# Block A: split of the angle stage into two software-pipelined halves across the Scalar, Vector and GpSimd engines

A Trainium2 kernel in raw Bass, reviewed for correctness before it was run.

## The reference

~~~python
import numpy as np
import jax
import jax.numpy as jnp
def _softmax(x, axis=-1):
    return jax.nn.softmax(x, axis=axis)
def _gelu(x):
    return jax.nn.gelu(x, approximate=True)
def _silu(x):
    return jax.nn.silu(x)
def _sigmoid(x):
    return jax.nn.sigmoid(x)
def _layernorm(x, axis=-1, eps=1e-05):
    m = jnp.mean(x, axis=axis, keepdims=True)
    v = jnp.var(x, axis=axis, keepdims=True)
    return (x - m) / jnp.sqrt(v + eps)
def _scatter_add(tgt, idx, src, axis=0):
    return tgt.at[idx].add(src)
def _segment_sum(src, seg, n):
    return jax.ops.segment_sum(src, seg, n)
kernel_name = 'mk_vit_tower_d1_tok_img2048_r4_ff6c5d'
def setup_inputs(seed: int=0):
    np.random.seed(seed)
    _w = jnp.asarray
    def _rec_inputs():
        import jax
        import jax.numpy as jnp
        _rk = jax.random.key(seed)
        x = -0.00286756 + 0.998052 * jax.random.normal(jax.random.fold_in(_rk, 1), (16, 192, 64, 2), jnp.float32)
        return x
    x = _rec_inputs()
    def _L0_tok_setup():
        import jax, jax.numpy as jnp
        import numpy as np
        H = 192
        N = 64
        CH = 1
        NSSM = 192
        L_VAL = 512
        key = jax.random.key(seed)
        k_dt, k_C = jax.random.split(key, 2)
        log_dt = np.log(0.001) + jax.random.uniform(k_dt, (H,), dtype=jnp.float32) * (np.log(0.1) - np.log(0.001))
        B_ri = jnp.concatenate([jnp.ones((NSSM, N, 1), jnp.float32), jnp.zeros((NSSM, N, 1), jnp.float32)], axis=-1)
        inv_A_real = jnp.full((NSSM, N), np.log(0.5), dtype=jnp.float32)
        A_imag = jnp.tile(np.pi * jnp.arange(N, dtype=jnp.float32)[None, :], (NSSM, 1))
        C_ri = jax.random.normal(k_C, (CH, H, N, 2), dtype=jnp.float32)
        return {'log_dt': log_dt, 'B_ri': B_ri, 'inv_A_real': inv_A_real, 'A_imag': A_imag, 'C_ri': C_ri, 'L': L_VAL}
    _L0_tok_all = _L0_tok_setup()
    _L0_tok_in = {k: v for k, v in _L0_tok_all.items() if k in ('log_dt', 'B_ri', 'inv_A_real', 'A_imag')}
    del _L0_tok_all
    def _L0_attn_setup():
        import jax, jax.numpy as jnp
        import numpy as np
        H = 8
        DK = 64
        DV = 128
        EPS = 1e-05
        ROPE_BASE = 10000.0
        def _rope(x):
            B, T, h, d = x.shape
            inv_freq = 1.0 / ROPE_BASE ** (jnp.arange(0, d, 2, dtype=jnp.float32) / d)
            t = jnp.arange(T, dtype=jnp.float32)
            freqs = t[:, None] * inv_freq[None, :]
            cos = jnp.cos(freqs)[None, :, None, :]
            sin = jnp.sin(freqs)[None, :, None, :]
            x1, x2 = (x[..., :d // 2], x[..., d // 2:])
            return jnp.concatenate([x1 * cos - x2 * sin, x2 * cos + x1 * sin], axis=-1)
        key = jax.random.key(seed)
        ks = jax.random.split(key, 7)
        hidden = 512
        B, T = (2, 512)
        w = 0.02
        return {'hidden_states': jax.random.normal(ks[0], (B, T, hidden), jnp.float32), 'Wq': jax.random.normal(ks[1], (hidden, H * DK), jnp.float32) * w, 'Wk': jax.random.normal(ks[2], (hidden, H * DK), jnp.float32) * w, 'Wv': jax.random.normal(ks[3], (hidden, H * DV), jnp.float32) * w, 'Wg': jax.random.normal(ks[4], (hidden, H * DV), jnp.float32) * w, 'Wo': jax.random.normal(ks[5], (H * DV, hidden), jnp.float32) * w, 'g_norm_weight': jnp.ones((DV,), jnp.float32)}
    _L0_attn_all = _L0_attn_setup()
    _L0_attn_in = {k: v for k, v in _L0_attn_all.items() if k in ('Wq', 'Wk', 'Wv', 'Wg', 'Wo', 'g_norm_weight')}
    del _L0_attn_all
    def _L0_ffn_setup():
        import jax, jax.numpy as jnp
        import numpy as np
        import math
        N_EMBD = 512
        N_HEAD = 16
        HEAD_DIM = N_EMBD // N_HEAD
        B, T = (2, 512)
        key = jax.random.key(seed)
        k1, k2, k3 = jax.random.split(key, 3)
        x = jax.random.normal(k1, (B, T, N_EMBD), dtype=jnp.float32)
        W_gate = jax.random.normal(k2, (N_HEAD, N_EMBD), dtype=jnp.float32) * 0.02
        W_qkv = jax.random.normal(k3, (3 * N_EMBD, N_EMBD), dtype=jnp.float32) * 0.02
        return {'x': x, 'W_gate': W_gate, 'W_qkv': W_qkv}
    _L0_ffn_all = _L0_ffn_setup()
    _L0_ffn_in = {k: v for k, v in _L0_ffn_all.items() if k in ('W_gate', 'W_qkv')}
    del _L0_ffn_all
    return {'x': x, 'L0_tok_log_dt': _L0_tok_in['log_dt'], 'L0_tok_B_ri': _L0_tok_in['B_ri'], 'L0_tok_inv_A_real': _L0_tok_in['inv_A_real'], 'L0_tok_A_imag': _L0_tok_in['A_imag'], 'L0_attn_Wq': _L0_attn_in['Wq'], 'L0_attn_Wk': _L0_attn_in['Wk'], 'L0_attn_Wv': _L0_attn_in['Wv'], 'L0_attn_Wg': _L0_attn_in['Wg'], 'L0_attn_Wo': _L0_attn_in['Wo'], 'L0_attn_g_norm_weight': _L0_attn_in['g_norm_weight'], 'L0_ffn_W_gate': _L0_ffn_in['W_gate'], 'L0_ffn_W_qkv': _L0_ffn_in['W_qkv']}
def reference(x, L0_tok_log_dt, L0_tok_B_ri, L0_tok_inv_A_real, L0_tok_A_imag, L0_attn_Wq, L0_attn_Wk, L0_attn_Wv, L0_attn_Wg, L0_attn_Wo, L0_attn_g_norm_weight, L0_ffn_W_gate, L0_ffn_W_qkv):
    import jax
    import jax.numpy as jnp
    def _L0_tok_ref(log_dt, B_ri, inv_A_real, A_imag, C_ri, L):
        import jax, jax.numpy as jnp
        import numpy as np
        H = 192
        N = 64
        CH = 1
        NSSM = 192
        L_VAL = 512
        dt = jnp.exp(log_dt)
        A = -jnp.exp(inv_A_real) + 1j * A_imag
        rep = H // A.shape[0]
        A = jnp.tile(A, (rep, 1))
        B = B_ri[..., 0] + 1j * B_ri[..., 1]
        B = jnp.tile(B, (rep, 1))[None]
        C = C_ri[..., 0] + 1j * C_ri[..., 1]
        C = (B[:, None, :, :] * C).reshape(-1, H, N)
        dtA = A * dt[:, None]
        C = C * (jnp.exp(dtA) - 1.0) / A
        ell = jnp.arange(L, dtype=jnp.float32)
        V = jnp.exp(dtA[:, :, None] * ell)
        K = 2.0 * jnp.einsum('chn,hnl->chl', C, V).real
        return K.astype(jnp.float32)
    def _L0_attn_ref(hidden_states, Wq, Wk, Wv, Wg, Wo, g_norm_weight):
        import jax, jax.numpy as jnp
        import numpy as np
        H = 8
        DK = 64
        DV = 128
        EPS = 1e-05
        ROPE_BASE = 10000.0
        def _rope(x):
            B, T, h, d = x.shape
            inv_freq = 1.0 / ROPE_BASE ** (jnp.arange(0, d, 2, dtype=jnp.float32) / d)
            t = jnp.arange(T, dtype=jnp.float32)
            freqs = t[:, None] * inv_freq[None, :]
            cos = jnp.cos(freqs)[None, :, None, :]
            sin = jnp.sin(freqs)[None, :, None, :]
            x1, x2 = (x[..., :d // 2], x[..., d // 2:])
            return jnp.concatenate([x1 * cos - x2 * sin, x2 * cos + x1 * sin], axis=-1)
        B, T, _ = hidden_states.shape
        q = (hidden_states @ Wq).reshape(B, T, H, DK)
        k = (hidden_states @ Wk).reshape(B, T, H, DK)
        v = (hidden_states @ Wv).reshape(B, T, H, DV)
        g = (hidden_states @ Wg).reshape(B, T, H, DV)
        q = _rope(q)
        k = _rope(k)
        gamma = 1.0 - jnp.exp2(-5.0 - jnp.arange(H, dtype=jnp.float32))
        idx = jnp.arange(T)
        diff = idx[:, None] - idx[None, :]
        causal = diff >= 0
        log2g = jnp.log2(gamma)[:, None, None]
        D = jnp.where(causal[None], jnp.exp2(log2g * jnp.where(causal, diff, 0)[None]), 0.0)
        scale = DK ** (-0.5)
        scores = jnp.einsum('bihd,bjhd->bhij', q * scale, k) * D[None]
        o = jnp.einsum('bhij,bjhd->bihd', scores, v)
        rms = jax.lax.rsqrt(jnp.mean(o * o, axis=-1, keepdims=True) + EPS)
        o = o * rms * g_norm_weight
        o = o * (g * jax.nn.sigmoid(g))
        return o.reshape(B, T, H * DV) @ Wo
    def _L0_ffn_ref(x, W_gate, W_qkv):
        import jax, jax.numpy as jnp
        import numpy as np
        import math
        N_EMBD = 512
        N_HEAD = 16
        HEAD_DIM = N_EMBD // N_HEAD
        B, T = (2, 512)
        Bb, Tt, C = x.shape
        H, hd = (N_HEAD, HEAD_DIM)
        gating = jax.nn.softmax(x @ W_gate.T, axis=-1)
        idx = jnp.argmax(gating, axis=-1)
        indicator = jax.nn.one_hot(idx, H, dtype=gating.dtype)
        top1_val = jnp.max(gating, axis=-1, keepdims=True)
        gating_top1 = indicator * top1_val
        qkv = x @ W_qkv.T
        q, k, v = jnp.split(qkv, 3, axis=-1)
        k = k.reshape(Bb, Tt, H, hd)
        v = v.reshape(Bb, Tt, H, hd)
        k_shared = jnp.einsum('bth,bthd->btd', indicator, k)
        v_shared = jnp.einsum('bth,bthd->btd', gating_top1, v)
        q = q.reshape(Bb, Tt, H, hd).transpose(0, 2, 1, 3)
        att = jnp.einsum('bhqd,bkd->bhqk', q, k_shared) * (1.0 / math.sqrt(hd))
        causal = jnp.tril(jnp.ones((Tt, Tt), dtype=bool))
        att = jnp.where(causal[None, None, :, :], att, -jnp.inf)
        att = jax.nn.softmax(att, axis=-1)
        y = jnp.einsum('bhqk,bkd->bhqd', att, v_shared)
        y = y.transpose(0, 2, 1, 3).reshape(Bb, Tt, C)
        return y
    h = _L0_tok_ref(L0_tok_log_dt, L0_tok_B_ri, L0_tok_inv_A_real, L0_tok_A_imag, x, 512)
    h = h + _L0_attn_ref(_layernorm(h, axis=-1), L0_attn_Wq, L0_attn_Wk, L0_attn_Wv, L0_attn_Wg, L0_attn_Wo, L0_attn_g_norm_weight)
    h = h + _L0_ffn_ref(_layernorm(h, axis=-1), L0_ffn_W_gate, L0_ffn_W_qkv)
    return h
_drawn_inputs = setup_inputs
def setup_inputs(seed=0):
    import zlib
    import numpy as np
    out = dict(_drawn_inputs(seed))
    spreads = {'L0_tok_inv_A_real': (-0.6931471824645996, 0.2), 'L0_attn_g_norm_weight': (1.0, 0.2)}
    factors = {}
    for name, (base, spread) in spreads.items():
        noise = np.random.default_rng([zlib.crc32(name.encode()), seed]).standard_normal(out[name].shape)
        drawn = base * np.exp(spread * noise) if base else spread * noise
        out[name] = jnp.asarray(drawn.astype(out[name].dtype))
    for name, factor in factors.items():
        out[name] = (out[name] * factor).astype(out[name].dtype)
    return out
~~~

## The kernel before

This version passed the check below.

Parts that the change does not touch are left out, as marked.

~~~python
from contextlib import ExitStack
import numpy as np
import concourse.bass as bass
from concourse import mybir
F32 = mybir.dt.float32
F32R = mybir.dt.float32r
BF16 = mybir.dt.bfloat16
ALU = mybir.AluOpType
ACT = mybir.ActivationFunctionType
AX = mybir.AxisListType.X
P = 128
BATCH, T, D = 16, 192, 512
NS = 64
PAIRS = BATCH // 2
TP = 2 * T
NT = TP // P
KC = D // P
EPS = 1e-5
HCH = 16
NCH = T // HCH
HALF = HCH // 2
NB0, NB1, NA = 16, 8, 4
NL = NB0 + NB1 + NA
AC = NA * BATCH
RH, RK, RV = 8, 64, 128
HG = RH // 2
BLOCKS = [(0, 0), (0, 1), (1, 1), (1, 2), (2, 2)]
NBLK = len(BLOCKS)
FH, FD = 16, 32
VW = FD + 1
PI = float(np.pi)
INV_2PI = float(np.float32(1.0 / (2.0 * np.pi)))
ROUND = float(1.5 * 2 ** 23)
# ... lines 34 to 36 left out
SCALE_F = float(FD) ** -0.5
class Signal:
    def __init__(self, sem, per, step=1):
        self.sem, self.per, self.step = sem, per, step
    def prime(self, eng):
        eng.sem_inc(self.sem, self.per * self.step + 1)
    def at(self, i, k):
        return i * (self.per * self.step) + ((self.per + k) * self.step + 1)
class Chain:
    def __init__(self, eng, signal, i):
        self.eng, self.counts, self.i, self.n = eng, signal, i, 0
    def then(self, instruction):
        self.n += 1
        instruction.then_inc(self.counts.sem, 1)
        self.eng.wait_ge(self.counts.sem, self.counts.at(self.i, self.n))
    def done(self):
        assert self.n == self.counts.per, (self.n, self.counts.per)
def bcast(ap, axis, n):
    v = ap.unsqueeze(axis)
    shape = list(v.shape)
    shape[axis] = n
    return v.broadcast_to(shape)
def block_a(nc, sem, sb, psum, hT, d):
    prm = sb("params", [P, 5, T])
# ... lines 61 to 66 left out
    dr = sb("dr", [P, T])
    tmp = sb("tmp_a", [P, 20, T])
    g4 = sb("g4", [P, 4, T])
    cin = sb("cin", [P, 2, 2, HCH, BATCH])
    ang = sb("ang", [P, 2, HCH, NL])
    turn = sb("turn", [P, 2, HCH, NL])
    red = sb("red", [P, 2, HCH, NL])
    absr = sb("absr", [P, 2, HCH, NL])
    dec = sb("dec", [P, 2, HCH, NL])
    mag = sb("mag", [P, 2, HCH, NL])
    sn = sb("sn", [P, 2, HCH, NL])
    cs = sb("cs", [P, 2, HCH, NL])
    msn = sb("msn", [P, 2, HCH, NL])
    mcs = sb("mcs", [P, 2, HCH, NL])
    p0 = sb("p0", [P, 2, HCH, NB0])
    q0 = sb("q0", [P, 2, HCH, NB0])
    xy = sb("xy", [P, 2, 2, HCH, NA])
    xyt = sb("xyt", [P, 4, HCH, NA])
    pc = sb("pc", [P, 2, 2, HALF, NB1, NB0])
    qs = sb("qs_a", [P, 2, 2, HALF, NB1, NB0])
    mt = sb("mt", [P, 2, HALF, NA, BATCH])
    m = sb("m", [P, 2, 2, HALF, NA, BATCH])
    param_in = sem("param_in")
    c_in = [Signal(sem(f"c_in{q}"), 1, 16) for q in range(2)]
    par_act = sem("par_act")
    par_dve = sem("par_dve")
    reduced = Signal(sem("angle_reduced"), 2)
    ang_chain = Signal(sem("angle_chain"), 14)
    decayed = Signal(sem("decay_ready"), 2)
    trig = Signal(sem("trig_ready"), 2)
    trig_step = Signal(sem("trig_step"), 2)
    scaled = Signal(sem("trig_scaled"), 2)
    basis = Signal(sem("basis_ready"), 2)
    xy_ready = Signal(sem("xy_ready"), 2)
    pool_chain = Signal(sem("pool_chain_a"), 6)
    v_ready = Signal(sem("v_ready"), 4)
    m_ready = Signal(sem("m_ready"), 4)
    summed = Signal(sem("k_summed"), 4)
    evac = Signal(sem("k_evacuated"), 4)
    ITERS = NCH // 2
    def chunks(eng, angles, build):
        angles(0, 0)
        with eng.Fori(0, ITERS - 1) as i:
            angles(i, 1)
            build(i, 0)
            angles(i + 1, 0)
            build(i, 1)
        angles(ITERS - 1, 1)
        build(ITERS - 1, 0)
        build(ITERS - 1, 1)
    def h0(i, q):
        return i * (2 * HCH) + q * HCH
    with nc.Block() as block:
        @block.sync
        def _(sp):
            for s in c_in:
                s.prime(sp)
            sp.dma_start(prm[:, :, :], d["params"]).then_inc(param_in, 16)
            sp.dma_start(cst[:, :], d["consts_a"]).then_inc(param_in, 16)
            def load(i, q):
                sp.wait_ge(m_ready.sem, m_ready.at(i - 1, 2 * q + 2))
                sp.dma_start(cin[:, q], d["c"][bass.ds(i * 2 + q, 1)].rearrange("o p f -> (o p) f")
                             ).then_inc(c_in[q].sem, 16)
            with sp.Fori(0, ITERS) as i:
                load(i, 0)
                load(i, 1)
        @block.scalar
        def _(act):
            for s in (trig, trig_step, basis, evac):
                s.prime(act)
            act.wait_ge(param_in, 32)
            nc.scalar.activation(ex[:, :, :], prm[:, 0:2, :], ACT.Exp).then_inc(par_act, 1)
            act.wait_ge(par_dve, 2)
            nc.scalar.activation(tmp[:, 0, :], dr[:, :], ACT.Tanh, scale=0.5).then_inc(par_act, 1)
            act.wait_ge(par_dve, 8)
            nc.scalar.activation(tmp[:, 1, :], tmp[:, 5, :], ACT.Sin, scale=0.5).then_inc(par_act, 1)
            nc.scalar.activation(tmp[:, 2, :], tmp[:, 5, :], ACT.Sin, scale=-0.5, bias=half_pi).then_inc(par_act, 1)
            def angles(i, q):
                act.wait_ge(reduced.sem, reduced.at(i, q + 1))
                act.wait_ge(scaled.sem, scaled.at(i - 1, q + 1))
                nc.scalar.activation(absr[:, q], red[:, q], ACT.Abs).then_inc(trig_step.sem, 1)
                nc.scalar.activation(sn[:, q], red[:, q], ACT.Sin)
                act.wait_ge(trig_step.sem, trig_step.at(i, q + 1))
                nc.scalar.activation(cs[:, q], absr[:, q], ACT.Sin, scale=-1.0, bias=half_pi)
                act.wait_ge(decayed.sem, decayed.at(i, q + 1))
                nc.scalar.activation(mag[:, q], dec[:, q], ACT.Exp).then_inc(trig.sem, 1)
                act.wait_ge(scaled.sem, scaled.at(i, q + 1))
                act.wait_ge(v_ready.sem, v_ready.at(i - 1, 2 * q + 2))
                lo, hi = slice(0, NS), slice(NS, P)
                nc.scalar.activation(p0[lo, q], mcs[lo, q, :, 0:NB0], ACT.Copy)
                nc.scalar.activation(p0[hi, q], msn[hi, q, :, 0:NB0], ACT.Copy)
                nc.scalar.activation(q0[lo, q], msn[lo, q, :, 0:NB0], ACT.Copy, scale=-1.0)
                nc.scalar.activation(q0[hi, q], mcs[hi, q, :, 0:NB0], ACT.Copy).then_inc(basis.sem, 1)
            def build(i, q):
                for f in range(2):
                    act.wait_ge(summed.sem, summed.at(i, 2 * q + f + 1))
                    nc.scalar.activation(hT[:, :, bass.ds(h0(i, q) + f * HALF, HALF)].rearrange("p x h -> p h x"),
                                         psum[:, 2 * q + f, :].rearrange("p (h x) -> p h x", h=HALF),
                                         ACT.Copy).then_inc(evac.sem, 1)
            chunks(act, angles, build)
        @block.vector
        def _(dve):
            for s in (reduced, ang_chain, scaled, v_ready):
                s.prime(dve)
            n = [0]
            def step(instruction):
                n[0] += 1
                instruction.then_inc(par_dve, 1)
                dve.wait_ge(par_dve, n[0])
            V = nc.vector
            a, dt = ex[:, 1, :], ex[:, 0, :]
            aim, br, bi = prm[:, 2, :], prm[:, 3, :], prm[:, 4, :]
            tn, sh, ch = tmp[:, 0, :], tmp[:, 1, :], tmp[:, 2, :]
            t = lambda k: tmp[:, k, :]
            dve.wait_ge(par_act, 1)
            step(V.tensor_tensor(w[:, :], aim, dt, ALU.mult))
            step(V.scalar_tensor_tensor(dr[:, :], a, -1.0, dt, ALU.mult, ALU.mult))
            step(V.tensor_scalar(t(3), w[:, :], INV_2PI, ROUND, ALU.mult, ALU.add))
            step(V.tensor_scalar(t(4), t(3), ROUND, None, ALU.subtract))
            step(V.scalar_tensor_tensor(t(6), t(4), -C1, w[:, :], ALU.mult, ALU.add))
            step(V.scalar_tensor_tensor(t(7), t(4), -C2, t(6), ALU.mult, ALU.add))
            step(V.scalar_tensor_tensor(t(8), t(4), -C3, t(7), ALU.mult, ALU.add))
            step(V.tensor_scalar(t(5), t(8), PI, -PI, ALU.min, ALU.max))
            step(V.tensor_tensor(t(9), a, a, ALU.mult))
            step(V.tensor_tensor(t(10), aim, aim, ALU.mult))
            step(V.tensor_tensor(t(11), t(9), t(10), ALU.add))
            step(V.reciprocal(t(9), t(11)))
            step(V.tensor_scalar(t(10), t(9), 2.0, None, ALU.mult))
            dve.wait_ge(par_act, 2)
            step(V.tensor_scalar(t(11), tn, -1.0, 1.0, ALU.mult, ALU.add))
            step(V.reciprocal(t(12), t(11)))
            step(V.scalar_tensor_tensor(t(13), tn, 2.0, t(12), ALU.mult, ALU.mult))
            dve.wait_ge(par_act, 4)
            step(V.scalar_tensor_tensor(t(14), sh, -2.0, sh, ALU.mult, ALU.mult))
            step(V.scalar_tensor_tensor(t(15), sh, 2.0, ch, ALU.mult, ALU.mult))
            step(V.scalar_tensor_tensor(t(16), t(14), 1.0, t(13), ALU.add, ALU.mult))
            step(V.tensor_tensor(t(17), t(16), t(14), ALU.add))
            step(V.scalar_tensor_tensor(t(18), t(13), 1.0, t(15), ALU.add, ALU.mult))
            step(V.tensor_tensor(t(3), br, t(17), ALU.mult))
            step(V.tensor_tensor(t(4), bi, t(18), ALU.mult))
            step(V.tensor_tensor(t(6), t(3), t(4), ALU.subtract))
            step(V.tensor_tensor(t(3), br, t(18), ALU.mult))
            step(V.tensor_tensor(t(4), bi, t(17), ALU.mult))
            step(V.tensor_tensor(t(7), t(3), t(4), ALU.add))
            step(V.tensor_tensor(t(3), t(6), a, ALU.mult))
            step(V.tensor_tensor(t(4), t(7), aim, ALU.mult))
            step(V.tensor_tensor(t(8), t(3), t(4), ALU.subtract))
            step(V.tensor_tensor(g4[:, 2, :], t(8), t(10), ALU.mult))
            step(V.tensor_tensor(t(3), t(6), aim, ALU.mult))
            step(V.tensor_tensor(t(4), t(7), a, ALU.mult))
            step(V.tensor_tensor(t(8), t(3), t(4), ALU.add))
            step(V.tensor_tensor(g4[:, 3, :], t(8), t(10), ALU.mult))
            step(V.tensor_scalar(g4[:, 0, :], g4[:, 2, :], sign, -1.0, ALU.mult, ALU.mult))
            step(V.tensor_scalar(g4[:, 1, :], g4[:, 3, :], sign, None, ALU.mult))
            def angles(i, q):
                c = Chain(dve, ang_chain, i)
                c.n = 7 * q
                wv = bcast(w[:, bass.ds(h0(i, q), HCH)], 2, NL)
                lvb = bcast(lv, 1, HCH)
                dve.wait_ge(trig.sem, trig.at(i - 1, q + 1))
                c.then(V.tensor_tensor(ang[:, q], wv, lvb, ALU.mult))
                c.then(V.tensor_scalar(turn[:, q], ang[:, q], INV_2PI, ROUND, ALU.mult, ALU.add))
                c.then(V.tensor_scalar(turn[:, q], turn[:, q], ROUND, None, ALU.subtract))
                f2 = lambda x: x.rearrange("p h l -> p (h l)")
                c.then(V.scalar_tensor_tensor(f2(ang[:, q]), f2(turn[:, q]), -C1, f2(ang[:, q]), ALU.mult, ALU.add))
                c.then(V.scalar_tensor_tensor(f2(ang[:, q]), f2(turn[:, q]), -C2, f2(ang[:, q]), ALU.mult, ALU.add))
                c.then(V.scalar_tensor_tensor(f2(ang[:, q]), f2(turn[:, q]), -C3, f2(ang[:, q]), ALU.mult, ALU.add))
                V.tensor_scalar(red[:, q], ang[:, q], PI, -PI, ALU.min, ALU.max).then_inc(reduced.sem, 1)
                dve.wait_ge(trig.sem, trig.at(i, q + 1))
                dve.wait_ge(xy_ready.sem, xy_ready.at(i - 1, q + 1))
                dve.wait_ge(basis.sem, basis.at(i - 1, q + 1))
                c.then(V.tensor_tensor(msn[:, q], sn[:, q], mag[:, q], ALU.mult))
                V.tensor_tensor(mcs[:, q], cs[:, q], mag[:, q], ALU.mult).then_inc(scaled.sem, 1)
            def build(i, q):
                dve.wait_ge(basis.sem, basis.at(i, q + 1))
                dve.wait_ge(scaled.sem, scaled.at(i, q + 1))
                for f in range(2):
                    hs = slice(f * HALF, (f + 1) * HALF)
                    dve.wait_ge(summed.sem, summed.at(i - 1, 2 * q + 2))
                    V.tensor_tensor(pc[:, q, f], bcast(p0[:, q, hs], 2, NB1),
                                    bcast(mcs[:, q, hs, NB0:NB0 + NB1], 3, NB0), ALU.mult)
                    V.tensor_tensor(qs[:, q, f], bcast(q0[:, q, hs], 2, NB1),
                                    bcast(msn[:, q, hs, NB0:NB0 + NB1], 3, NB0), ALU.mult).then_inc(v_ready.sem, 1)
            chunks(dve, angles, build)
        @block.gpsimd
        def _(pool):
            for s in (decayed, xy_ready, pool_chain, m_ready):
                s.prime(pool)
            G = nc.gpsimd
            pool.wait_ge(par_dve, 37)
            def angles(i, q):
                pool.wait_ge(trig.sem, trig.at(i - 1, q + 1))
                G.tensor_tensor(dec[:, q], bcast(dr[:, bass.ds(h0(i, q), HCH)], 2, NL),
                                bcast(lv, 1, HCH), ALU.mult).then_inc(decayed.sem, 1)
            def build(i, q):
                c = Chain(pool, pool_chain, i)
                c.n = 3 * q
                hs = bass.ds(h0(i, q), HCH)
                co, si = mcs[:, q, :, NB0 + NB1:NL], msn[:, q, :, NB0 + NB1:NL]
                pool.wait_ge(scaled.sem, scaled.at(i, q + 1))
                G.tensor_tensor(xyt[:, 0], bcast(g4[:, 0, hs], 2, NA), co, ALU.mult)
                G.tensor_tensor(xyt[:, 1], bcast(g4[:, 1, hs], 2, NA), si, ALU.mult)
                G.tensor_tensor(xyt[:, 2], bcast(g4[:, 2, hs], 2, NA), si, ALU.mult)
                c.then(G.tensor_tensor(xyt[:, 3], bcast(g4[:, 3, hs], 2, NA), co, ALU.mult))
                G.tensor_tensor(xy[:, q, 0], xyt[:, 0], xyt[:, 1], ALU.add)
                G.tensor_tensor(xy[:, q, 1], xyt[:, 2], xyt[:, 3], ALU.add).then_inc(xy_ready.sem, 1)
                pool.wait_ge(xy_ready.sem, xy_ready.at(i, q + 1))
                pool.wait_ge(c_in[q].sem, c_in[q].at(i, 1))
                pool.wait_ge(summed.sem, summed.at(i - 1, 2 * q + 2))
                for f in range(2):
                    fs = slice(f * HALF, (f + 1) * HALF)
                    G.tensor_tensor(mt[:, 0], bcast(cin[:, q, 0, fs], 2, NA), bcast(xy[:, q, 0, fs], 3, BATCH), ALU.mult)
                    c.then(G.tensor_tensor(mt[:, 1], bcast(cin[:, q, 1, fs], 2, NA),
                                           bcast(xy[:, q, 1, fs], 3, BATCH), ALU.mult))
                    G.tensor_tensor(m[:, q, f], mt[:, 0], mt[:, 1], ALU.add).then_inc(m_ready.sem, 1)
                    pool.wait_ge(m_ready.sem, m_ready.at(i, 2 * q + f + 1))
            chunks(pool, angles, build)
        @block.tensor
        def _(pe):
            summed.prime(pe)
            def build(i, q):
                for f in range(2):
                    pe.wait_ge(v_ready.sem, v_ready.at(i, 2 * q + f + 1))
                    pe.wait_ge(m_ready.sem, m_ready.at(i, 2 * q + f + 1))
                    pe.wait_ge(evac.sem, evac.at(i - 1, 2 * q + 2))
                    for h in range(HALF):
                        out = psum[:, 2 * q + f, h * AC:(h + 1) * AC]
                        rhs = m[:, q, f, h].rearrange("p a c -> p (a c)")
                        nc.tensor.matmul(out, pc[:, q, f, h].rearrange("p x y -> p (x y)"), rhs, start=True, stop=False)
                        last = nc.tensor.matmul(out, qs[:, q, f, h].rearrange("p x y -> p (x y)"), rhs,
                                                start=False, stop=True)
                    last.then_inc(summed.sem, 1)
            with pe.Fori(0, ITERS) as i:
                build(i, 0)
                build(i, 1)
def block_n(nc, sem, sb, psum, hT, w_hi, w_lo, ident, d):
    raw = sb("w_raw", [P, 2, KC, D])
    hp = sb("h_pair", [P, KC, TP])
    ht = sb("h_rows", [P, NT, D])
    xh = sb("x_rows_n", [P, NT, D])
    xt = sb("x_rows_t", [P, KC, TP])
    stats = sb("bn_n", [P, NT, 6])
    mv = sb("mv_n", [P, NT, 2])
    rs = sb("rs_n", [P, NT, 4])
    small = sb("small_n", [P, 3])
    half, eps, minus = small[:, 0:1], small[:, 1:2], small[:, 2:3]
    NW = 6
# ... lines 314 to 329 left out
    with nc.Block() as block:
# ... lines 331 to 350 left out
        def _(act):
# ... lines 352 to 356 left out
            with act.Fori(0, PAIRS) as i:
# ... lines 358 to 361 left out
                for t in range(NT):
                    act.wait_ge(rstd.sem, rstd.at(i, t + 1))
                    nc.scalar.activation(xh[:, t], ht[:, t], ACT.Identity, scale=rs[:, t, 2:3],
                                         bias=rs[:, t, 3:4]).then_inc(normed.sem, 1)
        @block.vector
# ... lines 367 to 387 left out
        def _(pool):
            pool_n.prime(pool)
            rstd.prime(pool)
            G = nc.gpsimd
# ... lines 392 to 395 left out
            with pool.Fori(0, PAIRS) as i:
                c = Chain(pool, pool_n, i)
                for t in range(NT):
                    pool.wait_ge(mean_var.sem, mean_var.at(i, t + 1))
                    pool.wait_ge(normed.sem, normed.at(i, 0))
                    c.then(G.tensor_tensor(rs[:, t, 0:1], mv[:, t, 1:2], eps, ALU.add))
                    c.then(G.tensor_tensor(rs[:, t, 2:3], rs[:, t, 0:1], half, ALU.pow))
                    c.then(G.tensor_tensor(rs[:, t, 1:2], mv[:, t, 0:1], minus, ALU.mult))
                    G.tensor_tensor(rs[:, t, 3:4], rs[:, t, 1:2], rs[:, t, 2:3], ALU.mult).then_inc(rstd.sem, 1)
                c.done()
# ... lines 406 to 423 left out
def block_r(nc, sem, sb, psum, arena, w_hi, w_lo, ident, d):
# ... lines 425 to 427 left out
    NC_R = NT * (RK // 2 + RK) + NBLK * P + 3 * NT * RH
# ... lines 429 to 437 left out
    def carve(pattern, *shape, **sizes):
        nonlocal o
        n = int(np.prod(shape))
        o += n
        return flat[:, o - n:o].rearrange(pattern, **sizes)
    v = carve("p (t f) -> p t f", NT, RH * RV, t=NT)
    gate = carve("p (t f) -> p t f", NT, RH * RV, t=NT)
# ... lines 445 to 481 left out
    QK = [(0, 1), (2, 3), (4, 5)]
    VB = [(6, 7), (2, 3), (6, 7)]
    TB = [(0, 1), (4, 5), (0, 1)]
    GB = [(2, 3), (4, 5), (6, 7)]
    SB = [(0, 1), (2, 3)]
    OB = [4, 5, 6]
    YB = 7
    WQ, WK, WV, WG = 0, 1, 2, 4
    with nc.Block() as block:
# ... lines 491 to 515 left out
        def _(act):
# ... lines 517 to 534 left out
            def g_tanh(i, t):
                for f in range(2):
                    act.wait_ge(g_sum.sem, g_sum.at(i, 2 * t + f + 1))
                    act.wait_ge(y_ready.sem, y_ready.at(i, 0))
                    nc.scalar.activation(gate[:, t, f * D:(f + 1) * D], psum[:, GB[t][f], :], ACT.Tanh,
                                         scale=0.5).then_inc(tanh.sem, 1)
            def o_squares(i, g, t):
                if t == 0:
# ... lines 543 to 548 left out
            def yt_evac(i, g, t):
# ... lines 550 to 553 left out
                nc.scalar.activation(yt[:, n % 2].rearrange("p h n -> p (h n)"), psum[:, YB, :], ACT.Copy
                                     ).then_inc(yt_out.sem, 1)
            def pair(i, ahead):
                v_evac(i, 0)
                qkt_evac(i, 0)
# ... lines 559 to 562 left out
                for t in range(NT):
                    g_tanh(i, t)
                if ahead:
                    split(i + 1)
                for g in range(2):
# ... lines 568 to 573 left out
            with act.Fori(0, PAIRS - 1) as i:
                pair(i, True)
            pair(PAIRS - 1, False)
        @block.vector
        def _(dve):
            for s in (x_low, roped, gated, s_mask, y_ready):
                s.prime(dve)
            V = nc.vector
# ... lines 582 to 585 left out
            def rope(i, t):
                for n in range(2):
                    dve.wait_ge(qk_sum.sem, qk_sum.at(i, 2 * t + n + 1))
                    dve.wait_ge(rope_rows.sem, rope_rows.at(i, 2 * t + n - 1) if t else rope_rows.at(i - 1, 2 * NT - 1 + n))
                    x = psum[:, QK[t][n], :].rearrange("p (h s f) -> p h s f", h=RH, s=2)
                    a = rt[:, n, 0].rearrange("p (x f) -> p x f", f=32)
# ... lines 592 to 602 left out
            def masked(i, h):
                dve.wait_ge(s_sum.sem, s_sum.at(i, h + 1))
                if h >= 2:
                    dve.wait_ge(pv_sum.sem, pv_sum.at(i, h - 1))
                else:
                    dve.wait_ge(pv_sum.sem, pv_sum.at(i - 1, RH - 1 + h))
                flat = psum[:, SB[h % 2][0]:SB[h % 2][1] + 1, :].rearrange("p b n -> p (b n)")
# ... lines 610 to 614 left out
            def gate_o(i, g, t):
                n = g * NT + t
                dve.wait_ge(norm.sem, norm.at(i, n + 1))
                dve.wait_ge(yt_sum.sem, yt_sum.at(i, n - 2) if g else yt_sum.at(i - 1, n + 4))
                for h in range(HG):
                    c = slice((g * HG + h) * RV, (g * HG + h + 1) * RV)
                    last = V.scalar_tensor_tensor(y[:, t, h * RV:(h + 1) * RV], psum[:, OB[t], h * RV:(h + 1) * RV],
                                                  rr[:, g, t, 3, h:h + 1], gate[:, t, c], ALU.mult, ALU.mult)
                last.then_inc(y_ready.sem, 1)
            def pair(i, ahead):
                for t in range(NT):
                    rope(i, t)
                for t in range(NT):
                    gates(i, t)
                if ahead:
                    split(i + 1)
                for h in range(HG):
# ... lines 632 to 640 left out
            with dve.Fori(0, PAIRS - 1) as i:
                pair(i, True)
            pair(PAIRS - 1, False)
        @block.gpsimd
        def _(pool):
            for s in (rope_rows, pool_r, norm):
                s.prime(pool)
            G = nc.gpsimd
# ... lines 649 to 652 left out
            def rope_add(i, t):
                for n in range(2):
                    pool.wait_ge(roped.sem, roped.at(i, 2 * t + n + 1))
                    if t:
                        pool.wait_ge(qkt_sum.sem, qkt_sum.at(i, 2 * t + n - 1))
                    else:
                        pool.wait_ge(qkt_sum.sem, qkt_sum.at(i - 1, 2 * NT - 1 + n))
                    G.tensor_tensor(rqk[:, n], rt[:, n, 0], rt[:, n, 1], ALU.add).then_inc(rope_rows.sem, 1)
            def norms(i, g, t, c):
                n = g * NT + t
                gs = gq[:, t, g * HG:(g + 1) * HG]
                r = lambda k: rr[:, g, t, k]
                pool.wait_ge(squares.sem, squares.at(i, n + 1))
                pool.wait_ge(y_ready.sem, y_ready.at(i, 0))
                c.then(G.tensor_tensor(r(0), ss[:, g, t], gq2[:, t, g * HG:(g + 1) * HG], ALU.mult))
                c.then(G.tensor_tensor(r(1), r(0), eps, ALU.add))
                c.then(G.tensor_tensor(r(2), r(1), half, ALU.pow))
                G.tensor_tensor(r(3), r(2), gs, ALU.mult).then_inc(norm.sem, 1)
            with pool.Fori(0, PAIRS) as i:
# ... lines 672 to 679 left out
        def _(pe):
            for s in (qk_sum, v_sum, g_sum, qkt_sum, s_sum, pv_sum, yt_sum):
                s.prime(pe)
            def project(t, w, bank):
                n = 0
                for k in range(KC):
                    for x, ww in ((xhi, w_hi), (xhi, w_lo), (xlo, w_hi)):
                        last = nc.tensor.matmul(psum[:, bank, :], x[:, k, t * P:(t + 1) * P], ww[:, w, k, :],
                                                start=n == 0, stop=n == 3 * KC - 1)
                        n += 1
                return last
            def transposes(i, t):
                for n in range(2):
# ... lines 693 to 700 left out
            def scores(i, h):
# ... lines 702 to 704 left out
                for b, (kt, qt) in enumerate(BLOCKS):
                    if b in (1, 3):
                        continue
                    width = 1 if b == 4 else 2
                    out = psum[:, SB[h % 2][b // 4], (b % 4) * P:(b % 4 + width) * P]
                    last = nc.tensor.matmul(out, kT[rows_h, h // 2, kt * P:(kt + 1) * P],
                                            qT[rows_h, h // 2, qt * P:(qt + width) * P], start=True, stop=True)
                last.then_inc(s_sum.sem, 1)
            def values(i, h):
                pe.wait_ge(s_mask.sem, s_mask.at(i, h + 1))
                hv = slice(h * RV, (h + 1) * RV)
                for b, (kt, qt) in enumerate(BLOCKS):
                    first = b == 0 or BLOCKS[b - 1][1] != qt
                    final = b == NBLK - 1 or BLOCKS[b + 1][1] != qt
                    out = psum[:, OB[qt], (h % HG) * RV:(h % HG + 1) * RV]
                    last = nc.tensor.matmul(out, st[:, h % 2, b * P:(b + 1) * P], v[:, kt, hv], start=first, stop=final)
                last.then_inc(pv_sum.sem, 1)
            def y_transposes(i, g):
# ... lines 723 to 767 left out
def block_f(nc, sem, sb, psum, ident, d):
    NW = 5
# ... lines 770 to 801 left out
    HB = 4
    NG = NT * FH // HB
# ... lines 804 to 856 left out
    WB = [0, 1, 2]
    XB = [3, 4, 5]
    KVB = [6, 2, 4]
    LB = [0, 4, 3]
    QB = [1, 5, 6]
    KT = [6, 7, 4]
    QT = [(7, 0, 1, 2), (0, 1, 2, 3), (5, 6, 7, 0)]
    SB = [1, 3]
    PTB = 5
    YB = [7, 0]
    GROUPS = [(t, c) for t in range(NT) for c in range(FH // HB)]
    def blocks(t):
        return [b for b, (_, qt) in enumerate(BLOCKS) if qt == t]
    def s_view(g, t):
        w = len(blocks(t)) * P
        return psum[:, SB[g % 2]:SB[g % 2] + 2, :].rearrange("p b n -> p (b n)")[:, 0:HB * w].rearrange(
            "p (h n) -> p h n", h=HB)
    with nc.Block() as block:
# ... lines 875 to 907 left out
        def _(act):
# ... lines 909 to 912 left out
            for n in range(NW):
                act.wait_ge(w_in[n % 2], 16 * (n // 2 + 1))
                nc.scalar.activation(w_hi[:, n], raw[:, n % 2], ACT.Copy, scale=gnorm if n < 2 else 1.0).then_inc(w_high, 1)
            def split(i):
                act.wait_ge(y_in.sem, y_in.at(i, 1))
                act.wait_ge(wo_sum.sem, wo_sum.at(i, 0))
                nc.scalar.activation(yhi[:, :, :], yraw, ACT.Copy).then_inc(y_high.sem, 1)
            def norm(i, t):
                act.wait_ge(rstd.sem, rstd.at(i, t + 1))
                act.wait_ge(x_sum.sem, x_sum.at(i, t - 1) if t >= 2 else x_sum.at(i - 1, t + 2))
                nc.scalar.activation(x2[:, t % 2], h2[:, t], ACT.Identity, scale=rs[:, t, 2:3], bias=rs[:, t, 3:4]
                                     ).then_inc(normed.sem, 1)
            def x_split(i, t):
# ... lines 926 to 947 left out
            def exps(i, g, t):
                act.wait_ge(s_neg.sem, s_neg.at(i, g + 1))
                act.wait_ge(pt_sum.sem, pt_sum.at(i, g - 1) if g >= 2 else pt_sum.at(i - 1, NG - 1 + g))
                w = len(blocks(t)) * P
                for h in range(HB):
                    last = nc.scalar.activation(pr[:, g % 2, h, 0:w], s_view(g, t)[:, h, :], ACT.Exp, scale=SCALE_F,
                                                bias=mx[:, g % 2, 1, h:h + 1])
                last.then_inc(probs.sem, 1)
            def pt_evac(i, g, t):
                act.wait_ge(pt_sum.sem, pt_sum.at(i, g + 1))
                act.wait_ge(y_sum.sem, y_sum.at(i, g - 1) if g >= 2 else y_sum.at(i - 1, NG - 1 + g))
                nc.scalar.activation(pT[:, g % 2, 0].rearrange("p h n -> p (h n)"), psum[:, PTB, :], ACT.Copy
                                     ).then_inc(pt_out_a.sem, 1)
            def pair(i, ahead):
                for t in range(NT):
                    norm(i, t)
                    x_split(i, t)
                logits_exp(i, 0)
                for t in range(NT):
# ... lines 967 to 969 left out
                    qt_evac(i, t)
                if ahead:
                    split(i + 1)
                exps(i, 0, 0)
# ... lines 974 to 978 left out
            with act.Fori(0, PAIRS - 1) as i:
                pair(i, True)
            pair(PAIRS - 1, False)
        @block.vector
        def _(dve):
# ... lines 984 to 986 left out
            V = nc.vector
# ... lines 988 to 990 left out
            V.tensor_tensor(gw_lo[:, :, :], gw_raw[:, :, :], gw_hi[:, :, :].bitcast(F32), ALU.subtract).then_inc(gw_split, 1)
            flat = lambda x: x.rearrange("p k n -> p (k n)")
            for n in range(NW):
                dve.wait_ge(w_high, n + 1)
                V.scalar_tensor_tensor(flat(w_lo[:, n]), flat(raw[:, n % 2]), gnorm if n < 2 else 1.0,
                                       flat(w_hi[:, n].bitcast(F32)), ALU.mult, ALU.subtract).then_inc(w_low, 1)
            def split(i):
# ... lines 998 to 1013 left out
            def pick(i, t, c):
                dve.wait_ge(lg_sum.sem, lg_sum.at(i, t + 1))
                c.then(V.tensor_copy(lg[:, t, 0], psum[:, LB[t], 0:FH]))
                c.then(V.reduce_max(sm[:, t, 0:1], lg[:, t, 0], AX))
                V.tensor_scalar(sm[:, t, 1:2], sm[:, t, 0:1], -1.0, None, ALU.mult).then_inc(lg_max.sem, 1)
                c.then(V.scalar_tensor_tensor(lg[:, t, 1], lg[:, t, 0], sm[:, t, 0:1], desc, ALU.is_equal, ALU.mult))
                c.then(V.reduce_max(sm[:, t, 3:4], lg[:, t, 1], AX))
                c.then(V.tensor_scalar(lg[:, t, 2], lg[:, t, 1], sm[:, t, 3:4], None, ALU.is_equal))
                dve.wait_ge(kv_sum.sem, kv_sum.at(i, t + 1))
                V.tensor_tensor(sel,
# ... lines 1024 to 1026 left out
                dve.wait_ge(y_sum.sem, y_sum.at(i, 0))
                c.then(V.reduce_sum(kv[:, t], sel.rearrange("p x h f -> p x f h"), AX))
                dve.wait_ge(kt_sum.sem, kt_sum.at(i, t))
                c.then(V.tensor_copy(ks[:, 0:4:2], bcast(kv[:, t, 0], 1, 2)))
                V.tensor_tensor(ks[:, 1:4:2], bcast(kv[:, t, 0], 1, 2), bcast(ks[:, 0].bitcast(F32), 1, 2),
                                ALU.subtract).then_inc(k_stacked.sem, 1)
                dve.wait_ge(lg_exp.sem, lg_exp.at(i, t + 1))
                c.then(V.reciprocal(sm[:, t, 4:5], sm[:, t, 2:3]))
                V.tensor_scalar(vx[:, t, 0:FD], kv[:, t, 1], sm[:, t, 4:5], None, ALU.mult).then_inc(v_ready.sem, 1)
            def q_stack(i, t):
                dve.wait_ge(q_high.sem, q_high.at(i, t + 1))
# ... lines 1038 to 1044 left out
            def row_max(i, g, t):
                dve.wait_ge(s_sum.sem, s_sum.at(i, g + 1))
                dve.wait_ge(probs.sem, probs.at(i, g - 1) if g >= 2 else probs.at(i - 1, NG - 1 + g))
                V.reduce_max(mx[:, g % 2, 0], s_view(g, t), AX).then_inc(s_max.sem, 1)
                dve.wait_ge(s_max.sem, s_max.at(i, g + 1))
                V.tensor_scalar(mx[:, g % 2, 1], mx[:, g % 2, 0], -SCALE_F, None, ALU.mult).then_inc(s_neg.sem, 1)
            def pt_evac(i, g, t):
                dve.wait_ge(pt_sum.sem, pt_sum.at(i, g + 1))
                dve.wait_ge(y_sum.sem, y_sum.at(i, g - 1) if g >= 2 else y_sum.at(i - 1, NG - 1 + g))
                if len(blocks(t)) == 2:
                    V.tensor_copy(pT[:, g % 2, 1].rearrange("p h n -> p (h n)"), psum[:, PTB + 1, :]
                                  ).then_inc(pt_out_d.sem, 1)
                else:
                    dve.sem_inc(pt_out_d.sem, 1)
            def normalise(i, g, t):
                yv = psum[:, YB[g % 2], 0:HB * VW].rearrange("p (h f) -> p h f", h=HB)
                dve.wait_ge(y_sum.sem, y_sum.at(i, g + 1))
                dve.wait_ge(added.sem, added.at(i, g - 1) if g >= 2 else added.at(i - 1, NG - 1 + g))
                V.reciprocal(den[:, g % 2], yv[:, :, FD]).then_inc(inv.sem, 1)
                dve.wait_ge(inv.sem, inv.at(i, g + 1))
                V.tensor_tensor(yn[:, g % 2], yv[:, :, 0:FD], bcast(den[:, g % 2], 2, FD), ALU.mult).then_inc(y_norm.sem, 1)
            def pair(i, ahead):
                c = Chain(dve, dve_f, i)
                add_h(i, 0)
# ... lines 1069 to 1078 left out
                c.done()
                if ahead:
                    split(i + 1)
                row_max(i, 0, 0)
# ... lines 1083 to 1090 left out
            with dve.Fori(0, PAIRS - 1) as i:
                pair(i, True)
            pair(PAIRS - 1, False)
        @block.gpsimd
        def _(pool):
            for s in (pool_f, rstd, added):
                s.prime(pool)
            G = nc.gpsimd
# ... lines 1099 to 1102 left out
            with pool.Fori(0, PAIRS) as i:
                c = Chain(pool, pool_f, i)
                for t in range(NT):
                    pool.wait_ge(mean_var.sem, mean_var.at(i, t + 1))
                    pool.wait_ge(normed.sem, normed.at(i, 0))
                    c.then(G.tensor_tensor(rs[:, t, 0:1], mv[:, t, 1:2], eps, ALU.add))
                    c.then(G.tensor_tensor(rs[:, t, 2:3], rs[:, t, 0:1], half, ALU.pow))
                    c.then(G.tensor_tensor(rs[:, t, 1:2], mv[:, t, 0:1], minus, ALU.mult))
# ... lines 1111 to 1238 left out
def program(nc, d):
    with ExitStack() as outer:
        def sem(name):
            return outer.enter_context(nc.semaphore(name))
        def scope(stack):
            def sb(name, shape, dt=F32):
                return stack.enter_context(nc.sbuf_tensor(name, shape, dt))
            return sb
        ident = scope(outer)("ident", [P, P])
        psum = outer.enter_context(nc.psum_tensor("psum", [P, 8, 512], F32))
# ... lines 1249 to 1282 left out
def kernel(**inputs):
# ... lines 1284 to 1308 left out
    for name, a in arrays.items():
        given["in_" + name] = np.ascontiguousarray(a)
        d[name] = nc.dram_tensor("in_" + name, a.shape, mybir.dt.from_np(a.dtype), kind="ExternalInput").ap()
    d["x_t"] = nc.dram_tensor("x_t", (PAIRS, P, KC * TP), F32, kind="Internal").ap()
    d["h_tok"] = nc.dram_tensor("h_tok", (PAIRS, P, NT * D), F32, kind="Internal").ap()
    d["y_t"] = nc.dram_tensor("y_t", (PAIRS, P, RH * TP), F32, kind="Internal").ap()
    d["out"] = nc.dram_tensor("out_rows", (BATCH * T, D), F32, kind="ExternalOutput").ap()
# ... lines 1316 to 1319 left out
~~~

## The change

The angle stage of each chunk is split in two, so that range reduction, trigonometry and decay for a later chunk are issued ahead of the scaling and basis copies that depend on them. A shared `pipeline` helper gives the Scalar, Vector and GpSimd engines the same order: finish the next chunk's second half, start the first half of the chunk after it, then build the current chunk. This should keep the Vector and Scalar engines from stalling on each other's round trip inside one chunk. The Vector chain counter falls from 14 to 12 because the `msn` product no longer takes a chain step.

~~~diff
--- before.py
+++ after.py
@@ -90,9 +90,9 @@
     c_in = [Signal(sem(f"c_in{q}"), 1, 16) for q in range(2)]
     par_act = sem("par_act")
     par_dve = sem("par_dve")
     reduced = Signal(sem("angle_reduced"), 2)
-    ang_chain = Signal(sem("angle_chain"), 14)
+    ang_chain = Signal(sem("angle_chain"), 12)
     decayed = Signal(sem("decay_ready"), 2)
     trig = Signal(sem("trig_ready"), 2)
     trig_step = Signal(sem("trig_step"), 2)
     scaled = Signal(sem("trig_scaled"), 2)
@@ -103,18 +103,27 @@
     m_ready = Signal(sem("m_ready"), 4)
     summed = Signal(sem("k_summed"), 4)
     evac = Signal(sem("k_evacuated"), 4)
     ITERS = NCH // 2
-    def chunks(eng, angles, build):
-        angles(0, 0)
+    def pipeline(first, second, build):
+        first(0, 0)
+        second(0, 0)
+        first(0, 1)
+        def turn(i, q, ahead):
+            one, two = ((i, 1), (i + 1, 0)) if q == 0 else ((i + 1, 0), (i + 1, 1))
+            if ahead or q == 0:
+                second(*one)
+            if ahead:
+                first(*two)
+            build(i, q)
+        return turn
+    def chunks(eng, first, second, build):
+        turn = pipeline(first, second, build)
         with eng.Fori(0, ITERS - 1) as i:
-            angles(i, 1)
-            build(i, 0)
-            angles(i + 1, 0)
-            build(i, 1)
-        angles(ITERS - 1, 1)
-        build(ITERS - 1, 0)
-        build(ITERS - 1, 1)
+            turn(i, 0, True)
+            turn(i, 1, True)
+        turn(ITERS - 1, 0, False)
+        turn(ITERS - 1, 1, False)
     def h0(i, q):
         return i * (2 * HCH) + q * HCH
     with nc.Block() as block:
         @block.sync
@@ -140,17 +149,18 @@
             nc.scalar.activation(tmp[:, 0, :], dr[:, :], ACT.Tanh, scale=0.5).then_inc(par_act, 1)
             act.wait_ge(par_dve, 8)
             nc.scalar.activation(tmp[:, 1, :], tmp[:, 5, :], ACT.Sin, scale=0.5).then_inc(par_act, 1)
             nc.scalar.activation(tmp[:, 2, :], tmp[:, 5, :], ACT.Sin, scale=-0.5, bias=half_pi).then_inc(par_act, 1)
-            def angles(i, q):
+            def trigonometry(i, q):
                 act.wait_ge(reduced.sem, reduced.at(i, q + 1))
                 act.wait_ge(scaled.sem, scaled.at(i - 1, q + 1))
                 nc.scalar.activation(absr[:, q], red[:, q], ACT.Abs).then_inc(trig_step.sem, 1)
                 nc.scalar.activation(sn[:, q], red[:, q], ACT.Sin)
                 act.wait_ge(trig_step.sem, trig_step.at(i, q + 1))
                 nc.scalar.activation(cs[:, q], absr[:, q], ACT.Sin, scale=-1.0, bias=half_pi)
                 act.wait_ge(decayed.sem, decayed.at(i, q + 1))
                 nc.scalar.activation(mag[:, q], dec[:, q], ACT.Exp).then_inc(trig.sem, 1)
+            def digits(i, q):
                 act.wait_ge(scaled.sem, scaled.at(i, q + 1))
                 act.wait_ge(v_ready.sem, v_ready.at(i - 1, 2 * q + 2))
                 lo, hi = slice(0, NS), slice(NS, P)
                 nc.scalar.activation(p0[lo, q], mcs[lo, q, :, 0:NB0], ACT.Copy)
@@ -162,9 +172,9 @@
                     act.wait_ge(summed.sem, summed.at(i, 2 * q + f + 1))
                     nc.scalar.activation(hT[:, :, bass.ds(h0(i, q) + f * HALF, HALF)].rearrange("p x h -> p h x"),
                                          psum[:, 2 * q + f, :].rearrange("p (h x) -> p h x", h=HALF),
                                          ACT.Copy).then_inc(evac.sem, 1)
-            chunks(act, angles, build)
+            chunks(act, trigonometry, digits, build)
         @block.vector
         def _(dve):
             for s in (reduced, ang_chain, scaled, v_ready):
                 s.prime(dve)
@@ -217,11 +227,11 @@
             step(V.tensor_tensor(t(8), t(3), t(4), ALU.add))
             step(V.tensor_tensor(g4[:, 3, :], t(8), t(10), ALU.mult))
             step(V.tensor_scalar(g4[:, 0, :], g4[:, 2, :], sign, -1.0, ALU.mult, ALU.mult))
             step(V.tensor_scalar(g4[:, 1, :], g4[:, 3, :], sign, None, ALU.mult))
-            def angles(i, q):
+            def reduce(i, q):
                 c = Chain(dve, ang_chain, i)
-                c.n = 7 * q
+                c.n = 6 * q
                 wv = bcast(w[:, bass.ds(h0(i, q), HCH)], 2, NL)
                 lvb = bcast(lv, 1, HCH)
                 dve.wait_ge(trig.sem, trig.at(i - 1, q + 1))
                 c.then(V.tensor_tensor(ang[:, q], wv, lvb, ALU.mult))
@@ -231,12 +241,13 @@
                 c.then(V.scalar_tensor_tensor(f2(ang[:, q]), f2(turn[:, q]), -C1, f2(ang[:, q]), ALU.mult, ALU.add))
                 c.then(V.scalar_tensor_tensor(f2(ang[:, q]), f2(turn[:, q]), -C2, f2(ang[:, q]), ALU.mult, ALU.add))
                 c.then(V.scalar_tensor_tensor(f2(ang[:, q]), f2(turn[:, q]), -C3, f2(ang[:, q]), ALU.mult, ALU.add))
                 V.tensor_scalar(red[:, q], ang[:, q], PI, -PI, ALU.min, ALU.max).then_inc(reduced.sem, 1)
+            def scale(i, q):
                 dve.wait_ge(trig.sem, trig.at(i, q + 1))
                 dve.wait_ge(xy_ready.sem, xy_ready.at(i - 1, q + 1))
                 dve.wait_ge(basis.sem, basis.at(i - 1, q + 1))
-                c.then(V.tensor_tensor(msn[:, q], sn[:, q], mag[:, q], ALU.mult))
+                V.tensor_tensor(msn[:, q], sn[:, q], mag[:, q], ALU.mult)
                 V.tensor_tensor(mcs[:, q], cs[:, q], mag[:, q], ALU.mult).then_inc(scaled.sem, 1)
             def build(i, q):
                 dve.wait_ge(basis.sem, basis.at(i, q + 1))
                 dve.wait_ge(scaled.sem, scaled.at(i, q + 1))
@@ -246,16 +257,16 @@
                     V.tensor_tensor(pc[:, q, f], bcast(p0[:, q, hs], 2, NB1),
                                     bcast(mcs[:, q, hs, NB0:NB0 + NB1], 3, NB0), ALU.mult)
                     V.tensor_tensor(qs[:, q, f], bcast(q0[:, q, hs], 2, NB1),
                                     bcast(msn[:, q, hs, NB0:NB0 + NB1], 3, NB0), ALU.mult).then_inc(v_ready.sem, 1)
-            chunks(dve, angles, build)
+            chunks(dve, reduce, scale, build)
         @block.gpsimd
         def _(pool):
             for s in (decayed, xy_ready, pool_chain, m_ready):
                 s.prime(pool)
             G = nc.gpsimd
             pool.wait_ge(par_dve, 37)
-            def angles(i, q):
+            def decay(i, q):
                 pool.wait_ge(trig.sem, trig.at(i - 1, q + 1))
                 G.tensor_tensor(dec[:, q], bcast(dr[:, bass.ds(h0(i, q), HCH)], 2, NL),
                                 bcast(lv, 1, HCH), ALU.mult).then_inc(decayed.sem, 1)
             def build(i, q):
@@ -279,9 +290,9 @@
                     c.then(G.tensor_tensor(mt[:, 1], bcast(cin[:, q, 1, fs], 2, NA),
                                            bcast(xy[:, q, 1, fs], 3, BATCH), ALU.mult))
                     G.tensor_tensor(m[:, q, f], mt[:, 0], mt[:, 1], ALU.add).then_inc(m_ready.sem, 1)
                     pool.wait_ge(m_ready.sem, m_ready.at(i, 2 * q + f + 1))
-            chunks(pool, angles, build)
+            chunks(pool, decay, lambda i, q: None, build)
         @block.tensor
         def _(pe):
             summed.prime(pe)
             def build(i, q):
~~~

## The check

The check is the build for the chip, then a run in the instruction-level simulator with its race detector on. The run must end, and the outputs must be finite and agree with the reference within bounds. The ways it can end:

A. it passes
B. a data race: two accesses to the same memory (SBUF, PSUM or DRAM) that nothing orders, a PSUM bank conflict among them
C. a semaphore race: a wait that different increments can meet, or an increment or clear that is not ordered with a wait and can change what the wait sees
D. deadlock or hang: instructions wait on each other for ever, whether the build finds the cycle, the simulator stops, or the run times out
E. NaN or inf turns up in an output or on the way
F. wrong values: finite, but they differ from the reference by more than the check allows
G. a read of memory that was never written or still holds another tile's data, or an access out of bounds
H. the build refuses the kernel: no space, an operand or instruction that the hardware rules do not allow, or a check of the builder such as low-precision accumulation
I. the chip stops the program with an error

## The review, before the run

**Coverage of the schedule.** The prologue runs `first(0,0)`, `second(0,0)`, `first(0,1)`. Trip i runs second(i,1), first(i+1,0), build(i,0), second(i+1,0), first(i+1,1), build(i,1). The tail runs second(last,1) and the two builds. Each half runs once per (i, q) in ascending order, so every `Signal.at` count keeps its meaning. The inner function `turn` is local to `pipeline` and `chunks`, so `reduce` still sees the SBUF tensor `turn`.

**Counts.** `reduce` makes six `c.then` calls from `c.n = 6 * q`, which is 12 per trip and matches `Signal(..., 12)`. `reduced`, `scaled`, `trig`, `trig_step`, `basis` and `decayed` each get two increments per trip from one engine. No wait can be met by a foreign increment.

**Deadlock.**
- Vector `scale(i+1,0)` needs `trig.at(i+1,1)`. Scalar issues that trigonometry before its own `build(i,0)`, so it does not wait for that build's sums.
- Scalar `digits(i+1,0)` needs `v_ready.at(i,2)`, and Vector `build(i,0)` is issued before `scale(i+1,0)`.
- Vector `scale(i,1)` needs `xy_ready.at(i-1,2)`. GpSimd reaches it without needing any later scale.
- The primed values satisfy the first trip: `trig.at(-1,2)` is 3, and 3 was primed.
- No cycle was found.

**Cross-engine buffers.**
- `sn`, `cs`, `mag`: rewritten after `scaled.at(i - 1, q + 1)`. Safe.
- `absr`: the same wait covers Scalar's own earlier read, through `trig`. Safe.
- `ang`, `turn`, `red`: rewritten after `trig.at(i - 1, q + 1)`. Safe.
- `dec`: the same `trig` wait on GpSimd. Safe.
- `p0`, `q0`: rewritten after `v_ready.at(i - 1, 2 * q + 2)`. Safe.
- `pc`, `qs`, `m` and the PSUM banks: `summed` and `evac` waits are unchanged. Safe.
- `msn` without its own increment: the `mcs` increment follows it on the same engine. `pc` already relied on the `qs` increment in this way. Safe.

**Least trusted place: rewriting `msn[:, q]` and `mcs[:, q]` in `scale`.** There are three earlier readers.
- GpSimd is covered by `xy_ready.at(i - 1, q + 1)`.
- Scalar is covered by `basis.at(i - 1, q + 1)`.
- The third reader is Vector itself. `build(i-1,q)` reads `mcs[:, q, hs, NB0:NB0 + NB1]` and `msn[:, q, hs, NB0:NB0 + NB1]`.

In the old order, the six chained steps of `angles` stood between that build and the `msn` write. Waiting on `ang_chain` counts from instructions issued after the build proved the build complete, although no line said so. In the new order, `build(i,0)` is followed directly by `scale(i+1,0)`. `build(i,1)` is likewise followed by `scale(i+1,1)` across the loop edge.

With numbers, `scale(1,0)` waits for `trig` ≥ 6, `xy_ready` ≥ 4 and `basis` ≥ 4. Trigonometry (1,0) depends on `reduced` and `scaled`. The `xy` work of (0,0) depends on `scaled`, and digits (0,0) precede the build. None of them follows the Vector `build(0,0)`. The count that would prove it, `v_ready.at(0,2)` = 7, is never waited for by Vector. So the last `qs` reads `msn[:, 0, 8:16, 16:24]`, and the very next Vector instruction overwrites `msn[:, 0]`. Only issue order separates the two.

A streaming in-order engine probably preserves the values, so wrong numbers are unlikely. The open question is whether the race detector accepts issue order for a same-engine write after read. The kernel's own habit points to no. GpSimd's wait on `m_ready.at(i, 2 * q + f + 1)` right after writing `m` protects only the reuse of `mt`, which is a same-engine write after read. The visible code that passed has no plain counterexample.

**Numerics, shapes, build.** Operands, dtypes and arithmetic are unchanged, and `i + 1` expressions were already used in the loop. No NaN, bounds or space risk is added.

Chances: A 41, B 52, C 2, D 2, E 0.5, F 1, G 0.5, H 0.5, I 0.5.

Forecast: B

## The result

The version failed with a data race.

~~~text
RaceCondition: Single-core race (core 0)
WRITE(msn) without proper synchronization with prior op READ(msn) which is DVE instruction #64, but this WRITE is only synchronized with DVE instructions through #62.
Prior Instruction I-415 : DVE TensorTensor out=[dt.float32@qs_a_set:[[4096, 128], [1, 1024]]] in=[dt.float32@q0_set:[[512, 128], [16, 8], [0, 8], [1, 16]], dt.float32@msn_set+16:[[896, 128], [28, 8], [1, 8], [0, 16]]] op=AluOpType.mult  update:S[v_ready]++1
Current Instruction I-426 : DVE TensorTensor wait:S[basis_ready]>=R[DVE_tmp_369] out=[dt.float32@msn_set:[[896, 128], [1, 448]]] in=[dt.float32@sn_set:[[896, 128], [1, 448]], dt.float32@mag_set:[[896, 128], [1, 448]]] op=AluOpType.mult 
~~~

## The repair

A later version passed the same check. Against the failing version:

~~~diff
--- before.py
+++ after.py
@@ -240,18 +240,19 @@
                 f2 = lambda x: x.rearrange("p h l -> p (h l)")
                 c.then(V.scalar_tensor_tensor(f2(ang[:, q]), f2(turn[:, q]), -C1, f2(ang[:, q]), ALU.mult, ALU.add))
                 c.then(V.scalar_tensor_tensor(f2(ang[:, q]), f2(turn[:, q]), -C2, f2(ang[:, q]), ALU.mult, ALU.add))
                 c.then(V.scalar_tensor_tensor(f2(ang[:, q]), f2(turn[:, q]), -C3, f2(ang[:, q]), ALU.mult, ALU.add))
                 V.tensor_scalar(red[:, q], ang[:, q], PI, -PI, ALU.min, ALU.max).then_inc(reduced.sem, 1)
             def scale(i, q):
                 dve.wait_ge(trig.sem, trig.at(i, q + 1))
                 dve.wait_ge(xy_ready.sem, xy_ready.at(i - 1, q + 1))
                 dve.wait_ge(basis.sem, basis.at(i - 1, q + 1))
+                dve.wait_ge(v_ready.sem, v_ready.at(i - 1, 2 * q + 2))
                 V.tensor_tensor(msn[:, q], sn[:, q], mag[:, q], ALU.mult)
                 V.tensor_tensor(mcs[:, q], cs[:, q], mag[:, q], ALU.mult).then_inc(scaled.sem, 1)
             def build(i, q):
                 dve.wait_ge(basis.sem, basis.at(i, q + 1))
                 dve.wait_ge(scaled.sem, scaled.at(i, q + 1))
                 for f in range(2):
                     hs = slice(f * HALF, (f + 1) * HALF)
                     dve.wait_ge(summed.sem, summed.at(i - 1, 2 * q + 2))
                     V.tensor_tensor(pc[:, q, f], bcast(p0[:, q, hs], 2, NB1),
~~~

## Why

The fault is a Vector write after a Vector read of `msn` that no awaited semaphore orders. The reader is the `qs` product in `build`, which takes `bcast(msn[:, q, hs, NB0:NB0 + NB1], 3, NB0)`. The writer is `V.tensor_tensor(msn[:, q], sn[:, q], mag[:, q], ALU.mult)` in the new `scale`.

The tool's operands identify the pair. The prior instruction writes `qs_a_set` at offset 0 and reads `msn_set+16` over eight rows, which is q = 0, f = 0. The current one writes all 448 elements of `msn[:, 0]`.

Counting Vector instructions in code order places them in the loop:

- Parameter steps: 37, so #1 to #37.
- `reduce(0, 0)`: six chained steps and `red`, #38 to #44.
- `scale(0, 0)`: #45 and #46.
- `reduce(0, 1)`: #47 to #53.
- Trip 0, `scale(0, 1)`: #54 and #55.
- Trip 0, `reduce(1, 0)`: #56 to #62.
- Trip 0, `build(0, 0)`: `pc` #63, `qs` #64, `pc` #65, `qs` #66.
- Trip 0, `scale(1, 0)`: the `msn` write is #67.

The message's "#64" and "through #62" fall exactly where this count predicts. In `scale(1, 0)`, before #67, Vector waits for three counts:

- `trig.at(1, 1)` = 6 comes from a Scalar activation that first waited for `reduced.at(1, 1)`, the increment of #62.
- `xy_ready.at(0, 1)` = 4 and `basis.at(0, 1)` = 4 both prove no Vector instruction later than the `scaled` increment of `scale(0, 0)`, which is #46.

The best proof is therefore #62, and the four instructions of the build lie after it.

The earlier order passed because `angles(i + 1, 0)` followed `build(i, 0)` directly. Its chained steps and its `red` instruction came after the build and were waited for before `msn` was written. That proof existed only through position. The pipelining moved `reduce(i + 1, 0)` in front of `build(i, 0)` and so lost it. The same holds for q = 1, where `build(i, 1)` is followed by `scale(i + 1, 1)` in the next trip or the tail. The message does not reach that case, nor the `mcs` write against the `pc` reads.

The repair adds `dve.wait_ge(v_ready.sem, v_ready.at(i - 1, 2 * q + 2))` before both writes in `scale`. For `scale(1, 0)` the target is 7. `v_ready` is primed to 5 and the two `qs` products of `build(0, 0)` raise it to 7, so the wait proves #66 complete, and with it #63 to #65. For `scale(1, 1)` the target is 9, reached by `build(0, 1)`. On the first trip the targets are 3 and 5, which priming already meets.

The wait cannot deadlock, because the increments it needs come from Vector instructions earlier in the same stream. It adds a real ordering edge, so it cures the fault and does not merely silence the check. One line covers both buffers and both values of q.

The drop from 14 to 12, `c.n = 6 * q` and the lost chain step on `msn` did not cause the reported `msn` race: that step's wait came after the `msn` write. It would have ordered the `mcs` write after the build, but not the `msn` write. The repaired version keeps all three and passes. Scalar and GpSimd needed no change.

The runs do not show whether any value was ever wrong, since the tool stopped at an ordering fault.

## On a chip

Not settled. The Trainium skill's page "VectorE: DVE Perf Modes" says that the drain between Vector instructions is no data-visibility fence and measures stale data for an unsynchronised read after a write on this engine, but it measures no write after a read between two instructions. In-order streaming may well keep the values right; if it did not, scaled sines of a later chunk would enter `qs` for the present one.

## The review in hindsight

The review was right, and the step that decided it was listing three earlier readers of `msn` and `mcs` instead of stopping at the two other engines. It then asked what each wait in `scale` proves, and found that "None of them follows the Vector `build(0,0)`". It also named the count that would prove it, "`v_ready.at(0,2)` = 7", which is the wait the repair adds. It explained why the old order passed as well, by the chained steps that used to stand after the build.

One small difference: it pointed at "the last `qs`", which is f = 1, while the tool named the f = 0 product two Vector instructions earlier. Both are uncovered for the same reason.

The forecast was held at 52 against 41 because it left open whether issue order alone is accepted for a same-engine write after read. The run answers that for this engine: it is not.

## What to carry to other kernels

When a loop is software-pipelined, list for every rewritten buffer the readers on the writing engine too, not only those on other engines. For each one, find an awaited count that comes, directly or through another engine's wait, from that reader or, as here, from a later compute instruction on the same in-order engine, not from a sequencer-only `sem_inc` with no wait or drain before it; for a reader on the writing engine an explicit drain between the two serves too; this race detector does not take issue order on one Vector queue as proof. Work moved in front of a reader can no longer vouch for it, so a proof that held through position must become an explicit wait or an explicit drain.
